# A change to a kernel

A Trainium2 kernel in raw Bass. Each change is traced through the code before it is run; then its result is given, and at the end why.

## The inputs

From the reference program:

~~~python
kernel_name = 'mk_flamingo_gated_d4_seqx_r8_c6f1cf'
~~~

The reference program's inputs, by name, type and shape:

~~~text
x: float32 [4, 256, 128]
ctx_1024: float32 [4, 256, 128]
mask_BxSxS2_bk0: bool [4, 256, 256]
g_xattn: float32 [4]
g_ffn: float32 [4]
L0_xattn_Wq: float32 [128, 128]
L0_xattn_Wk: float32 [128, 128]
L0_xattn_Wv: float32 [128, 128]
L0_xattn_Wo: float32 [128, 128]
L0_ffn_W_Q: float32 [128, 128]
L0_ffn_W_K: float32 [128, 128]
L0_ffn_W_O: float32 [128, 128]
L0_ffn_W_inv: float32 [128, 128]
L0_ffn_V_fwd: float32 [8, 128, 64]
L0_ffn_W_fwd: float32 [8, 128, 64]
L0_ffn_U_fwd: float32 [8, 128, 64]
L0_ffn_b_fwd: float32 [8, 128]
L0_ffn_V_inv: float32 [8, 128, 64]
L0_ffn_W_inv_exp: float32 [8, 128, 64]
L0_ffn_U_inv: float32 [8, 128, 64]
L0_ffn_b_inv: float32 [8, 128]
L0_ffn_router_w1: float32 [128, 128]
L0_ffn_router_b1: float32 [128]
L0_ffn_router_w2: float32 [8, 128]
L0_ffn_router_b2: float32 [8]
L0_ffn_alpha_bi: float32 []
L0_ffn_expert_bias: float32 [8]
L1_xattn_Wq: float32 [1024, 128]
L1_xattn_Wkv: float32 [2048, 128]
L1_xattn_Wo: float32 [128, 1024]
L1_xattn_nbias: float32 [1]
L1_ffn_centroids: float32 [8, 128]
L1_ffn_gamma: float32 [8, 128]
L1_ffn_beta: float32 [8, 128]
L1_ffn_W1: float32 [8, 512, 128]
L1_ffn_b1: float32 [8, 512]
L1_ffn_W2: float32 [8, 128, 512]
L1_ffn_b2: float32 [8, 128]
L2_ffn_kernel: float32 [128, 128]
L2_ffn_bias: float32 [128]
L2_ffn_a: float32 [128, 16]
L2_ffn_b: float32 [16, 128]
L3_xattn_ln_l_w: float32 [128]
L3_xattn_ln_l_b: float32 [128]
L3_xattn_ln_c_w: float32 [128]
L3_xattn_ln_c_b: float32 [128]
L3_xattn_Wq: float32 [128, 1024]
L3_xattn_Wkv: float32 [128, 2048]
L3_xattn_Wo: float32 [1024, 128]
L3_xattn_bo: float32 [128]
L3_ffn_gate_w: float32 [8, 128]
L3_ffn_gate_k: float32 [8, 128, 512]
L3_ffn_up_k: float32 [8, 128, 512]
L3_ffn_down_k: float32 [8, 512, 128]
L3_ffn_sh_gate: float32 [128, 256]
L3_ffn_sh_up: float32 [128, 256]
L3_ffn_sh_down: float32 [256, 128]
~~~

## The kernel

This version passes the check below. Parts that the changes do not touch are left out, as marked.

~~~python
from contextlib import ExitStack
import numpy as np
import concourse.bass as bass
from concourse import mybir
F32 = mybir.dt.float32
F32R = mybir.dt.float32r
U8 = mybir.dt.uint8
ALU = mybir.AluOpType
ACT = mybir.ActivationFunctionType
AX = mybir.AxisListType
P = 128
B, S, D = 4, 256, 128
T = B * S
NT = T // P
H = 16
HALF = 512
E = 8
BLK = 32
GH = P // BLK
NG = H // GH
DH8 = D // H
DH = 64
NQ = 4
QW = 4 * DH
NKT = 4
BIG = 3.0e38
EPS = 1e-5
IEPS = 1e-32
CLIP = 11.0
ROUND = 12582912.0
SMALL = {}
# ... lines 32 to 43 left out
W_A = 2 * P
W_F0 = 4 * P
W_B = 4 * QW
W_F1 = 1024
W_F3 = 1536
W_SH = 768
# ... lines 50 to 52 left out
        self.eng, self.sem = eng, sem
        self.base, self.i, self.per, self.local = 0, None, 0, 0
    def loop(self, i, per):
        self.i, self.per, self.local = i, per, 0
    def end(self, passes):
        assert self.local == self.per, (self.local, self.per)
        self.base += passes * self.per
        self.i, self.per, self.local = None, 0, 0
# ... lines 61 to 69 left out
    def step(self, ins):
        self.done(ins)
        self.wait()
class Signal:
    def __init__(self, sem, per, passes):
        self.sem, self.per, self.passes = sem, per, passes
    def at(self, call, i, k):
        return i * self.per + (call * self.per * self.passes + k)
def build(nc, x, ctx_tok, ctx_t, mask, small, wa0, wf0, wb1, wf1, wa2, wb3, wf3, out):
    stack = ExitStack()
    with stack:
        def sb(name, shape, dt=F32):
            return stack.enter_context(nc.sbuf_tensor(name, shape, dt))
        def sem(name):
            return stack.enter_context(nc.semaphore(name))
        sm = sb("small_operands", [P, N_SMALL])
        res = sb("residual", [P, NT, D])
        xn = sb("normed_tokens", [P, NT, D])
        xf = sb("normed_t", [P, T])
        xh = sb("normed_t_high", [P, T], F32R)
        xl = sb("normed_t_low", [P, T], F32R)
        out_t = sb("sublayer_out_t", [P, T])
        ctok = sb("context_tokens", [P, NT, D])
        ch = sb("context_t_high", [P, T], F32R)
        cl = sb("context_t_low", [P, T], F32R)
        gate = sb("tanh_gates", [P, 8])
        mask_u8 = sb("mask_bytes", [P, 2 * T], U8)
        w_floor_t = sb("score_floor", [P, 1])
        w_floor = w_floor_t[:, :]
# ... lines 99 to 104 left out
        raw_a = sb("raw_a", [P, E * W_F1])
        raw_b = sb("raw_b", [P, E * W_F3 + W_SH])
        RA0, RF0 = 0, NG * W_A
        RB3 = 0
        RB1, RA2, CAP = 0, NQ * W_B, NQ * W_B + NG * W_A
        cap = raw_b[:, CAP:CAP + B * 2 * S].rearrange("p (b k q) -> p b k q", b=B, k=2)
        NWF, NWR = 8192, 9472
        wf = sb("work", [P, NWF])
        wr = sb("work_split", [P, NWR], F32R)
        def col(name, a=0, n=None):
            at, width = SMALL[name]
            return sm[:, at + a:at + (width if n is None else a + n)]
        ident = col("ident")
        ps = stack.enter_context(nc.psum_tensor("banks", [P, 8, HALF], F32))
        def bank(i, n=1):
            return ps[:, i, :] if n == 1 else ps[:, i:i + n, :].rearrange("p a b -> p (a b)")
        def half(t, h):
            return t[:, h * HALF:(h + 1) * HALF]
        def mm3(o, w, m, start=True, stop=True):
            nc.tensor.matmul(o, w[0], m[0], start=start, stop=False)
            nc.tensor.matmul(o, w[0], m[1], start=False, stop=False)
            return nc.tensor.matmul(o, w[1], m[0], start=False, stop=stop)
        ld = {n: sem("loaded_" + n) for n in ("x", "ctx_t", "ctx_tok", "small", "mask", "a0", "f0", "b1", "f1", "a2", "b3", "f3")}
# ... lines 128 to 132 left out
        s_ve = sem("ln_variance_ready")
        s_pow = sem("ln_power_ready")
# ... lines 135 to 137 left out
        s_xs = sem("ln_half_split")
# ... lines 139 to 144 left out
        def signals(prefix, passes, **per):
            return {k: Signal(sem(f"{prefix}_{k}"), n, passes) for k, n in per.items()}
# ... lines 147 to 200 left out
        def back_dve(dve, order, r, n, signal=None):
            for h in range(2):
                dve.wait_ge(s_rt, 2 * r + h + 1)
                t = res[:, 4 * h:4 * h + 4, :].rearrange("p t d -> p (t d)")
                ins = nc.vector.scalar_tensor_tensor(out=t, in0=bank(6 + h), scalar=gate[:, n:n + 1], in1=t,
# ... lines 206 to 212 left out
        A = signals("a", NG, w=2, q=4, hi=4, y=4, km=8, v=2, mx=16, red=16, m2=2, mt=2, yf=2, s=8, p=8, pv=8,
                    raw=2, rt=2, att=2)
# ... lines 215 to 235 left out
        def small_pe(pe, c, m):
            def at(i, name, k):
                pe.wait_ge(A[name].sem, A[name].at(c, i, k))
            def project(i, x, k):
                h = x % 2
                at(i, "w", 2 * (x // 2) + 2)
                if k:
                    at(i, "y", 2 * x + 1)
                src = (half(ch, h), half(cl, h)) if k else (half(xh, h), half(xl, h))
                mm3(bank(5), (a_wh[:, k * P:(k + 1) * P], a_wl[:, k * P:(k + 1) * P]), src).then_inc(A["q"].sem, 1)
# ... lines 246 to 262 left out
            def scores(x, u):
                b, kb = 2 * (x % 2) + u // 2, u % 2
                for j in range(GH):
                    last = nc.tensor.matmul(ps[:, 2 * (u % 2) + j // 2, (j % 2) * S:(j % 2 + 1) * S],
                                            a_km[j][:, b * S + kb * P:b * S + (kb + 1) * P],
                                            a_yf[:, b * S:(b + 1) * S], start=True, stop=True)
                last.then_inc(A["s"].sem, 1)
            def values(i, x, u):
                if u == 0:
                    at(i, "v", x + 1)
                at(i, "p", 4 * x + u + 1)
                for j in range(GH):
                    last = nc.tensor.matmul(ps[BLK * j:BLK * (j + 1), 4, (u // 2) * S:(u // 2 + 1) * S],
                                            a_vg[:, 4 * (x % 2) + u, j, :], a_p[u % 2][:, j * S:(j + 1) * S],
                                            start=u % 2 == 0, stop=u % 2 == 1)
                last.then_inc(A["pv"].sem, 1)
# ... lines 279 to 323 left out
        def small_act(act, c):
# ... lines 325 to 330 left out
            def at(i, name, k):
                act.wait_ge(A[name].sem, A[name].at(c, i, k))
            def high(i, x, k, used=True):
                at(i, "q", 2 * x + k + 1)
                if used:
                    at(i, "y", 2 * (x - 1) + k + 1)
                nc.scalar.activation(half(a_hi, k), bank(5), ACT.Copy).then_inc(A["hi"].sem, 1)
            def value_tiles(i, x):
                t = slice(4 * (x % 2), 4 * (x % 2) + 4)
                nc.scalar.activation(a_vg[:, t, :, 0:DH8],
                                     vsrc[:, t, bass.ds((i + x // 2) * BLK, BLK)].rearrange("p t (j d) -> p t j d", j=GH),
                                     ACT.Copy).then_inc(A["v"].sem, 1)
# ... lines 343 to 352 left out
                nc.scalar.activation(half(a_raw, x % 2), bank(4), ACT.Copy).then_inc(A["raw"].sem, 1)
# ... lines 354 to 367 left out
        def small_weights(dve, c, i, raw, r0):
# ... lines 369 to 371 left out
            nc.vector.tensor_tensor(a_wl, wqk, a_wh.bitcast(F32), ALU.subtract).then_inc(A["w"].sem, 1)
        def small_dve(dve, order, c, raw, r0):
            def at(i, name, k):
                dve.wait_ge(A[name].sem, A[name].at(c, i, k))
            def stack(i, x, k):
                at(i, "hi", 2 * x + k + 1)
                nc.vector.scalar_tensor_tensor(out=half((a_y, a_ky)[k], x % 2), in0=half(a_hi, k).bitcast(F32),
                                               scalar=col(("lo_q", "lo_k")[k]), in1=bank(5),
                                               op0=ALU.mult, op1=ALU.add).then_inc(A["y"].sem, 1)
            def masked_keys(i, x, heads=range(GH)):
                at(i, "y", 2 * x + 2)
                for j in heads:
                    nc.vector.tensor_scalar(half(a_km[j], x % 2), half(a_ky, x % 2).bitcast(F32), col("one_rows"),
                                            col("head", j, 1), ALU.add, ALU.mult).then_inc(A["km"].sem, 1)
# ... lines 386 to 390 left out
            def minus(i, x):
# ... lines 392 to 397 left out
                nc.vector.tensor_tensor(lo.bitcast(F32R), nm, hi, ALU.subtract).then_inc(A["m2"].sem, 1)
# ... lines 399 to 402 left out
            def normalise(i, x):
                at(i, "rt", x + 1)
                h = x % 2
                sums = bank(5).rearrange("p (t j c) -> p t j c", t=4, j=GH)
                rec = a_rec[:, 4 * h:4 * h + 4, :]
                order.step(nc.vector.reciprocal(rec, sums[:, :, :, DH8]))
                nc.vector.tensor_tensor(
                    a_att[:, 4 * h:4 * h + 4, bass.ds(i * BLK, BLK)].rearrange("p t (j d) -> p t j d", j=GH),
                    sums[:, :, :, 0:DH8], rec.unsqueeze(3).to_broadcast((P, 4, GH, DH8)), ALU.mult)\
                    .then_inc(A["att"].sem, 1)
# ... lines 413 to 453 left out
        def small_out_pe(pe):
            pe.wait_ge(A["att"].sem, A["att"].at(0, NG, 0))
            for h in range(2):
                for t in range(4 * h, 4 * h + 4):
                    last = nc.tensor.transpose(ps[:, h, (t % 4) * P:(t % 4 + 1) * P], a_att[:, t, :], ident)
                last.then_inc(s_ot, 1)
            pe.wait_ge(s_oc, 2)
            tokens_pe(a_att_t, col("wo0"))
        def small_out_act(act):
# ... lines 463 to 706 stand in the diff
                s = src[:, 4 * h:4 * h + 4, :].rearrange("p t d -> p (t d)")
                order.done(nc.vector.scalar_tensor_tensor(out=r, in0=s, scalar=gate[:, n:n + 1], in1=r,
                                                          op0=ALU.mult, op1=ALU.add))
            order.wait()
        def pick_max(order, oh, s, t1, m):
# ... lines 712 to 719 left out
        def split_stack(order, w, at, last=False):
            hi, lo = stk[:, :, at:at + E], stk[:, :, at + E:at + 2 * E]
            order.step(nc.vector.tensor_copy(hi.bitcast(F32R), w))
            ins = nc.vector.tensor_tensor(lo.bitcast(F32R), w, hi, ALU.subtract)
            if last:
                ins.then_inc(s_st, 1)
# ... lines 726 to 735 left out
        def softmax_dve(dve, order, n):
            order.step(nc.vector.tensor_reduce(mcol, lg, AX.X, ALU.max))
            nc.vector.tensor_tensor(lg, lg, mcol.unsqueeze(2).to_broadcast((P, NT, E)), ALU.subtract).then_inc(s_lx, 1)
# ... lines 739 to 754 left out
        def stack_act(act, n, wt):
            act.wait_ge(s_sk, n + 1)
            nc.scalar.activation(wt[0:BLK, :], ps[0:BLK, 6:8, :].rearrange("p a b -> p (a b)"), ACT.Copy).then_inc(s_wt, 1)
        F = signals("f0", NKT, w=8, x=4, yw=4, xs=4, z=4, u=4, acc=4)
        s_fp, s_fh, s_fl, s_fc, s_fb, s_fo = [sem("f0_" + n) for n in ("product", "high", "low", "sums_split", "bias", "whole")]
# ... lines 760 to 774 left out
        def f0_pe(pe, m):
            pe.wait_ge(s_xs, 2 * m + 2)
            pe.wait_ge(s_fc, 1)
            src = {"x": (xh[:, :], xl[:, :]), "cum": f_ik, "q": f_q, "k": f_k, "iq": f_iq}
            low = {2: 1, 3: 2, 4: 1, 5: 3}
            for j, (w, s, _) in enumerate(f_steps):
                if j in low:
                    pe.wait_ge(s_fl, low[j])
# ... lines 783 to 794 left out
            with pe.Fori(0, NKT) as i:
                def at(name, k):
                    pe.wait_ge(F[name].sem, F[name].at(0, i, k))
                def products(n):
# ... lines 799 to 804 left out
                    mm3(bank(h), [v[:, 0:P] for v in f_vw[br]], [half(v, h) for v in q]).then_inc(F["x"].sem, 1)
# ... lines 806 to 819 left out
            pe.wait_ge(F["acc"].sem, F["acc"].at(0, NKT, 0))
# ... lines 821 to 825 left out
        def f0_act(act):
            for j, (_, _, dst) in enumerate(f_steps):
                act.wait_ge(s_fp, j + 1)
                if dst is None:
                    ins = nc.scalar.activation(f_h[j - 4], bank(2 * (j % 3), 2), ACT.Gelu, bias=col("rb1"))
                else:
                    ins = nc.scalar.activation(dst[0], bank(2 * (j % 3), 2), ACT.Copy)
# ... lines 833 to 841 left out
        def f0_dve(dve, order):
# ... lines 843 to 857 left out
            for br in range(2):
                dve.wait_ge(s_lg, br + 1)
                src = ps[:, 6 + br, 0:NT * E].rearrange("p (t e) -> p t e", t=NT)
# ... lines 861 to 872 left out
            with dve.Fori(0, NKT) as i:
                order.loop(i, 4)
                def at(name, k):
                    dve.wait_ge(F[name].sem, F[name].at(0, i, k))
# ... lines 877 to 894 left out
                def add(n):
                    h = n % 2
                    at("u", n + 1)
                    at("acc", max(0, n - 1))
                    nc.vector.tensor_tensor(half(out_t, h), half(out_t, h), bank(6 + h), ALU.add)\
                        .then_inc(F["acc"].sem, 1)
# ... lines 901 to 909 left out
            dve.wait_ge(F["acc"].sem, F["acc"].at(0, NKT, 0))
# ... lines 911 to 928 left out
        def f1_pe(pe, m):
# ... lines 930 to 949 left out
            def body(i, last_pass):
                def at(name, k):
                    pe.wait_ge(G[name].sem, G[name].at(0, i, k))
# ... lines 953 to 959 left out
                    last.then_inc(G["dn"].sem, 1)
# ... lines 961 to 973 left out
            pe.wait_ge(G["acc"].sem, G["acc"].at(0, PASSES, 0))
# ... lines 975 to 980 left out
                def at(name, k):
                    act.wait_ge(G[name].sem, G[name].at(0, i, k))
# ... lines 983 to 997 left out
            def body(i, last_pass):
                for n in range(4):
                    h = n % 2
                    pool.wait_ge(G["t"].sem, G["t"].at(0, i, n + 1))
                    pool.wait_ge(G["acc"].sem, G["acc"].at(0, i, max(0, n - 1)))
                    nc.gpsimd.tensor_tensor(half(out_t, h), half(out_t, h), g_t[h], ALU.add).then_inc(G["acc"].sem, 1)
            passes(pool, body)
        def f1_dve(dve, order):
# ... lines 1006 to 1037 left out
                    nc.vector.tensor_tensor(g_b1[s], g_shift[:, bass.ds(i * (2 * NF) + s * NF, NF)], expert("b1", NF), ALU.add)
# ... lines 1039 to 1042 left out
            def body(i, last_pass):
                def at(name, k):
                    dve.wait_ge(G[name].sem, G[name].at(0, i, k))
# ... lines 1046 to 1067 left out
                dve.wait_ge(G["dn"].sem, G["dn"].at(0, i, 4 * q + 4))
                dve.wait_ge(G["cc"].sem, G["cc"].at(0, i, s + 1))
                dve.wait_ge(G["acc"].sem, G["acc"].at(0, i, max(0, q - 1)))
# ... lines 1071 to 1107 left out
        def f3_pe(pe, m):
# ... lines 1109 to 1125 left out
            def body(i, last_pass, shared):
                steps = SHARED if shared else FULL
                def at(name, k):
                    pe.wait_ge(K[name].sem, K[name].at(0, i, k))
# ... lines 1130 to 1136 left out
                        .then_inc(K["dn"].sem, 1)
# ... lines 1138 to 1153 left out
            pe.wait_ge(K["acc"].sem, K["acc"].at(0, PASSES, 2))
            back_pe(pe)
        def f3_act(act):
            softmax_act(act, 3)
            stack_act(act, 2, k_wt)
            def body(i, shared):
                steps = SHARED if shared else FULL
                def at(name, k):
                    act.wait_ge(K[name].sem, K[name].at(0, i, k))
                def high(n):
                    at("a", n + 1)
                    at("dn", max(0, n - 1))
                    nc.scalar.activation(k_a[n % 2][0], k_af[n % 2], ACT.Copy).then_inc(K["ah"].sem, 1)
# ... lines 1167 to 1182 left out
        def f3_pool(pool):
            pool.wait_ge(s_wt, 3)
            def body(i, count):
                for n in range(count):
                    h = n % 2
                    pool.wait_ge(K["t"].sem, K["t"].at(0, i, n + 1))
                    pool.wait_ge(K["acc"].sem, K["acc"].at(0, i, max(0, n - 1)))
                    nc.gpsimd.tensor_tensor(half(out_t, h), half(out_t, h), k_t[h], ALU.add).then_inc(K["acc"].sem, 1)
# ... lines 1191 to 1193 left out
        def f3_dve(dve, order):
# ... lines 1195 to 1207 left out
            dve.wait_ge(ld["f3"], 16)
            def piece(i, s, k):
# ... lines 1210 to 1212 left out
                if k < 2:
                    ins = nc.vector.tensor_copy(hi[:, c], w[:, c])
                elif k < 4:
                    dve.wait_ge(K["w"].sem, K["w"].at(0, i, 5 * s + k - 1))
                    ins = nc.vector.tensor_tensor(lo[:, c], w[:, c], hi[:, c].bitcast(F32), ALU.subtract)
                else:
                    ins = nc.vector.tensor_copy(k_sel[s], sm[:, bass.ds(i * (2 * P) + (s * P + SMALL["sel_e"][0]), P)])
                ins.then_inc(K["w"].sem, 1)
            for k in range(5):
                piece(0, 0, k)
            def body(i, last_pass, shared):
                steps = SHARED if shared else FULL
                def at(name, k):
                    dve.wait_ge(K[name].sem, K[name].at(0, i, k))
                def low(n):
                    at("ah", n + 1)
                    at("dn", max(0, n - 1))
                    nc.vector.tensor_tensor(k_a[n % 2][1], k_af[n % 2], k_a[n % 2][0].bitcast(F32), ALU.subtract)\
                        .then_inc(K["al"].sem, 1)
                def weigh(q):
# ... lines 1233 to 1235 left out
                    if shared:
                        ins = nc.vector.tensor_copy(k_t[h], bank(4 + h))
                    else:
                        at("cc", q // 2 + 1)
                        ins = nc.vector.tensor_tensor(k_t[h], bank(4 + h), half(k_cw, h), ALU.mult)
                    ins.then_inc(K["t"].sem, 1)
                for n in range(len(steps)):
# ... lines 1243 to 1245 left out
                    nc.vector.tensor_tensor(k_af[n % 2], k_sg[n % 2], bank(2 + n % 2), ALU.mult).then_inc(K["a"].sem, 1)
                    if n >= 1:
                        low(n - 1)
                    if not shared:
# ... lines 1250 to 1252 left out
                        if 2 <= n % 8 <= 6:
# ... lines 1254 to 1261 left out
                            elif k < 2:
                                w = raw_b[:, E * W_F3:E * W_F3 + W_SH]
                                hi, lo = k_w[0][0][:, 0:W_SH], k_w[0][1][:, 0:W_SH]
                                if k == 0:
                                    ins = nc.vector.tensor_copy(hi, w)
                                else:
                                    dve.wait_ge(s_kw, 1)
                                    ins = nc.vector.tensor_tensor(lo, w, hi.bitcast(F32), ALU.subtract)
                                ins.then_inc(s_kw, 1)
# ... lines 1271 to 1278 left out
        def split_ctx(dve, order):
            dve.wait_ge(ld["ctx_t"], 16)
            order.step(nc.vector.tensor_copy(ch[:, :], out_t[:, :]))
            nc.vector.tensor_tensor(cl[:, :], out_t[:, :], ch[:, :].bitcast(F32), ALU.subtract).then_inc(s_ctx, 1)
        block = stack.enter_context(nc.Block())
        @block.sync
        def _(sp):
            def load(dst, src, name):
                sp.dma_start(dst, src).then_inc(ld[name], 16)
# ... lines 1288 to 1292 left out
            load(mask_u8[:, :], mask, "mask")
            load(raw_b[:, RB1:RB1 + NQ * W_B], wb1, "b1")
            load(ctok[:, :, :], ctx_tok, "ctx_tok")
            load(raw_b[:, RA2:RA2 + NG * W_A], wa2, "a2")
            sp.wait_ge(A["w"].sem, A["w"].at(0, NG, 0))
            sp.wait_ge(F["w"].sem, F["w"].at(0, NKT, 0))
# ... lines 1299 to 1306 stand in the diff
            sp.dma_start(out, res[:, :, :]).then_inc(s_out, 16)
            sp.wait_ge(s_out, 16)
        @block.gpsimd
        def _(pool):
            nc.gpsimd.memset(mhalf[:, :], -0.5).then_inc(s_init, 1)
            pool.wait_ge(s_init, 1)
            norm_pool(pool, 0)
            small_pool(pool, 0)
# ... lines 1315 to 1320 stand in the diff
            small_pool(pool, 1)
            norm_pool(pool, 4)
            norm_pool(pool, 5)
# ... lines 1324 to 1329 stand in the diff
        @block.scalar
        def _(act):
            act.wait_ge(ld["small"], 16)
            nc.scalar.activation(gate[:, :], col("gates"), ACT.Tanh).then_inc(s_gate, 1)
            norm_act(act, 0)
            act.wait_ge(s_vp, 1)
            nc.scalar.activation(a_vall, bank(0, 2), ACT.Copy).then_inc(s_va, 1)
# ... lines 1337 to 1353 left out
        def _(dve):
            order = Order(dve, s_dve)
            dve.wait_ge(ld["small"], 16)
            quant_dve_max(dve)
            dve.wait_ge(ld["x"], 16)
            norm_dve_tokens(dve, order, 0, res, xn)
            dve.wait_ge(ld["a0"], 16)
            small_weights(dve, 0, 0, raw_a, RA0)
            norm_dve_split(dve, order, 0, xh, xl)
# ... lines 1363 to 1382 stand in the diff
            norm_dve_split(dve, order, 3, xh, xl)
            f1_dve(dve, order)
            tokens_in(dve, order, 3, xn)
            back_dve(dve, order, 2, 3)
            norm_dve_tokens(dve, order, 4, res, xn)
            dve.wait_ge(ld["a2"], 16)
# ... lines 1389 to 1396 left out
            for h in range(2):
                dve.wait_ge(s_rt, 2 * 3 + h + 1)
                r = xn[:, 4 * h:4 * h + 4, :]
                order.done(nc.vector.tensor_tensor(r, bank(6 + h).rearrange("p (t d) -> p t d", t=4),
                                                   col("quant_bias").unsqueeze(1).to_broadcast((P, 4, D)), ALU.add))
            order.wait()
            tokens_in(dve, order, 5, xn)
            norm_dve_tokens(dve, order, 6, ctok, xn)
# ... lines 1405 to 1413 stand in the diff
            norm_dve_split(dve, order, 8, xh, xl)
            f3_dve(dve, order)
            back_dve(dve, order, 4, 7, s_res)
        @block.tensor
        def _(pe):
            pe.wait_ge(ld["small"], 16)
            norm_pe(pe, 0, 0)
            pe.wait_ge(ld["ctx_t"], 16)
            for t in range(NT):
                last = nc.tensor.matmul(ps[:, t // 4, (t % 4) * P:(t % 4 + 1) * P], out_t[:, t * P:(t + 1) * P],
                                        col("wv0"), start=True, stop=True)
            last.then_inc(s_vp, 1)
            pe.wait_ge(s_va, 1)
            pe.wait_ge(s_ctx, 1)
            small_pe(pe, 0, 0)
            small_out_pe(pe)
# ... lines 1430 to 1436 stand in the diff
            small_pe(pe, 1, 4)
            norm_pe(pe, 5, 5)
            quant_pe(pe)
            pe.wait_ge(s_xf, 2 * 5 + 2)
            pe.wait_ge(s_qw, 1)
# ... lines 1442 to 1448 stand in the diff
    return np.ascontiguousarray(a.reshape(NT, P, D).transpose(1, 0, 2))
def small_heads(wq, wk):
    a = np.zeros((P, NG, W_A), np.float32)
    for g in range(NG):
# ... lines 1453 to 1471 left out
def layout(v):
    f = np.float32
    sm = np.zeros((P, N_SMALL), f)
    def put(name, a, rows=slice(None)):
        at, width = SMALL[name]
# ... lines 1477 to 1548 left out
    arrays = dict(
        x=tokens_first(v["x"]), ctx_tok=tokens_first(c), ctx_t=np.ascontiguousarray(c.reshape(T, D).T),
        mask=np.ascontiguousarray(v["mask_BxSxS2_bk0"].reshape(B, S, 2, P).transpose(3, 0, 2, 1)).reshape(P, 2 * T),
# ... lines 1552 to 1561 left out
~~~

## The check

Each version is built for the chip and then run in the instruction-level simulator with its race detector on. The run must end, and the outputs must be finite and agree with the reference within bounds. A version can fail by a data race, a semaphore race, a deadlock, NaN or inf, wrong values, a read of memory that it has not written, or a refusal by the build. The simulator fills memory that was never written with NaN and refuses most reads of bytes that still belong to an earlier tile. The race detector takes semaphore waits and drains, with what follows from them, as order. Queue order serves between TensorE's matmuls and transposes, except in the row-tile case below; on another engine it does not order a compute instruction's write after an earlier compute instruction's read, whatever the distance. It also counts as data races, when nothing orders them, two engines on one PSUM bank and 32-partition quadrant, reads included; two matmuls from different row tiles of one tiling mode into one bank and quadrant; and two Pool instructions in which different Q7 cores both read or both write the same 16 partitions, the cores being counted from each operand's start partition. A wait on an engine's compute instruction covers its earlier compute instructions. Most reads of SBUF or PSUM bytes last written under another tensor's name are refused, padding included.

## Change 1, to the kernel above

~~~diff
--- before.py
+++ after.py
@@ -463,244 +463,290 @@
             for h in range(2):
                 act.wait_ge(s_ot, h + 1)
                 nc.scalar.activation(half(a_att_t, h), bank(h), ACT.Copy).then_inc(s_oc, 1)
-        W = signals("w", NQ, w=3, qk=8, eh=12, el=12, vp=4, va=4, s=8, y=8, p=8, ps=8, pv=8, pvc=4, dn=4,
+        W = signals("w", NQ, w=2, qk=8, eh=12, el=12, vp=4, va=4, s=8, y=8, p=8, ps=8, pv=8, pvc=4, dn=4,
                     rec=4, rb=4, at=4, o=4, acc=4)
-        s_winit = sem("w_cleared")
+        s_wcl, s_winit = sem("w_keys_cleared"), sem("w_cleared")
         w_q = (wr[:, 0:1024], wr[:, 1024:2048])
         w_k = [(wr[:, 2048 + 2048 * h:3072 + 2048 * h], wr[:, 3072 + 2048 * h:4096 + 2048 * h]) for h in range(2)]
         w_w = (wr[:, 6144:6912], wr[:, 6912:7680])
         w_v = wf[:, 0:2048].rearrange("p (t c) -> p t c", t=NT)
         w_p = [wf[:, 2048 + 1024 * k:3072 + 1024 * k] for k in range(3)]
         w_ps = [wf[:, 5120 + 512 * k:5632 + 512 * k] for k in range(2)]
-        w_pv, w_at, w_rec, w_wo = wf[:, 6144:6656], wf[:, 6656:7168], wf[:, 7168:7424], wf[:, 7424:7680]
+        w_pv, w_at, w_rec = wf[:, 6144:6656], wf[:, 6656:7168], wf[:, 7168:7424]
         w_den, w_ones = wf[:, 7680:7936], wf[:, 7936:7968]
-        def wide_pe(pe, c, m):
-            pe.wait_ge(s_xs, 2 * m + 2)
-            pe.wait_ge(s_winit, c + 1)
-            with pe.Fori(0, NQ) as i:
-                def at(name, k):
-                    pe.wait_ge(W[name].sem, W[name].at(c, i, k))
-                def project(k):
-                    p, h = k // 2, k % 2
-                    for n in range(2):
-                        at("el", 3 * (k - 1) + (1, 3)[n] if k else 0)
-                        w = [t[:, n * QW + p * P:n * QW + (p + 1) * P] for t in w_w]
-                        src = (half(ch, h), half(cl, h)) if n else (half(xh, h), half(xl, h))
-                        if k == 1:
-                            at("va", 3 + n)
-                        mm3(bank(6 + n), w, src).then_inc(W["qk"].sem, 1)
-                def scores(g):
-                    b = g % 4
-                    if b % 2 == 0:
-                        at("el", 3 * (g // 2) + 3)
-                    if g < 2:
-                        at("y", 0)
-                    else:
-                        at("y", g - 1)
+        def wide_passes(eng, body):
+            with eng.Fori(0, NQ - 1) as i:
+                body(i, True)
+            body(NQ - 1, False)
+        def wide_pe(pe, c, m, raw, r0):
+            def at(i, name, k):
+                pe.wait_ge(W[name].sem, W[name].at(c, i, k))
+            def project(i, k):
+                p, h = k // 2 % 2, k % 2
+                at(i, "w", 2 * (k // 4) + 2)
+                for n in range(2):
+                    w = [t[:, n * QW + p * P:n * QW + (p + 1) * P] for t in w_w]
+                    src = (half(ch, h), half(cl, h)) if n else (half(xh, h), half(xl, h))
+                    if n == 1 and k in (3, 4, 5):
+                        at(i, "el", 3 * k)
+                    mm3(bank(6 + n), w, src).then_inc(W["qk"].sem, 1)
+            def value_tiles(n):
+                for t in range(2):
+                    tile = slice((2 * (n % 4) + t) * P, (2 * (n % 4) + t + 1) * P)
+                    last = mm3(ps[:, 6 + n % 2, t * QW:(t + 1) * QW], (ch[:, tile], cl[:, tile]),
+                               [v[:, 2 * QW:3 * QW] for v in w_w])
+                last.then_inc(W["vp"].sem, 1)
+            def scores(i, g):
+                b = g % 4
+                if b % 2 == 0:
+                    at(i, "el", 3 * (g // 2) + 3)
+                if g >= 2:
+                    at(i, "y", g - 1)
+                for h in range(2):
+                    for kb in range(2):
+                        keys = slice(b * S + kb * P, b * S + (kb + 1) * P)
+                        last = mm3(ps[:, 2 * (g % 2) + h, kb * S:(kb + 1) * S], [t[:, keys] for t in w_k[h]],
+                                   [t[:, b * S:(b + 1) * S] for t in w_q])
+                last.then_inc(W["s"].sem, 1)
+            def values(i, g):
+                b, p = g % 4, g // 4
+                at(i, "p", g + 1)
+                if g == 0:
+                    at(i, "va", 4)
+                elif g % 2 == 0:
+                    at(i, "pvc", g // 2)
+                for kb in range(2):
                     for h in range(2):
-                        for kb in range(2):
-                            keys = slice(b * S + kb * P, b * S + (kb + 1) * P)
-                            last = mm3(ps[:, 2 * (g % 2) + h, kb * S:(kb + 1) * S], [t[:, keys] for t in w_k[h]],
-                                       [t[:, b * S:(b + 1) * S] for t in w_q])
-                    last.then_inc(W["s"].sem, 1)
-                def values(g):
-                    b, p = g % 4, g // 4
-                    at("p", g + 1)
-                    if g % 2 == 0:
-                        at("pvc", g // 2)
-                    for kb in range(2):
-                        for h in range(2):
-                            last = nc.tensor.matmul(ps[DH * h:DH * (h + 1), 4, (b % 2) * S:(b % 2 + 1) * S],
-                                                    w_v[:, 2 * b + kb, (2 * p + h) * DH:(2 * p + h + 1) * DH],
-                                                    w_p[g % 3][:, (2 * h + kb) * S:(2 * h + kb + 1) * S],
-                                                    start=kb == 0, stop=kb == 1)
-                    last.then_inc(W["pv"].sem, 1)
-                def denominators(k):
-                    at("at", k)
-                    at("ps", 2 * k + 2)
-                    for h in range(2):
-                        for b in range(2):
-                            r = BLK * (2 * h + b)
-                            last = nc.tensor.matmul(ps[r:r + BLK, 5, 0:S], w_ones, w_ps[b][:, h * S:(h + 1) * S],
-                                                    start=True, stop=True)
-                    last.then_inc(W["dn"].sem, 1)
-                def spread(k):
-                    at("rec", k + 1)
+                        last = nc.tensor.matmul(ps[DH * h:DH * (h + 1), 4, (b % 2) * S:(b % 2 + 1) * S],
+                                                w_v[:, 2 * b + kb, (2 * p + h) * DH:(2 * p + h + 1) * DH],
+                                                w_p[g % 3][:, (2 * h + kb) * S:(2 * h + kb + 1) * S],
+                                                start=kb == 0, stop=kb == 1)
+                last.then_inc(W["pv"].sem, 1)
+            def denominators(i, k):
+                if k:
+                    at(i, "at", k)
+                at(i, "ps", 2 * k + 2)
+                for h in range(2):
                     for b in range(2):
-                        last = nc.tensor.matmul(ps[:, 5, b * S:(b + 1) * S], col("spread", b * P, P), w_rec,
+                        r = BLK * (2 * h + b)
+                        last = nc.tensor.matmul(ps[r:r + BLK, 5, 0:S], w_ones, w_ps[b][:, h * S:(h + 1) * S],
                                                 start=True, stop=True)
-                    last.then_inc(W["rb"].sem, 1)
-                def output(k):
-                    at("at", k + 1)
-                    at("el", 10)
-                    at("acc", k)
-                    for t in range(4):
-                        last = nc.tensor.matmul(ps[:, 6, t * P:(t + 1) * P], w_at[:, t * P:(t + 1) * P],
-                                                w_wo[:, (k // 2) * P:(k // 2 + 1) * P], start=True, stop=True)
-                    last.then_inc(W["o"].sem, 1)
-                at("w", 3)
-                at("acc", 0)
-                project(0)
-                for n in range(4):
-                    if n < 2:
-                        at("el", (1, 3)[n])
-                    else:
-                        at("va", n - 1)
-                    for t in range(2):
-                        tile = slice((2 * n + t) * P, (2 * n + t + 1) * P)
-                        last = mm3(ps[:, 6 + n % 2, t * QW:(t + 1) * QW], (ch[:, tile], cl[:, tile]),
-                                   [v[:, 2 * QW:3 * QW] for v in w_w])
-                    last.then_inc(W["vp"].sem, 1)
-                project(1)
-                scores(0)
-                scores(1)
+                last.then_inc(W["dn"].sem, 1)
+            def spread(i, k):
+                at(i, "rec", k + 1)
+                for b in range(2):
+                    last = nc.tensor.matmul(ps[:, 5, b * S:(b + 1) * S], col("spread", b * P, P), w_rec,
+                                            start=True, stop=True)
+                last.then_inc(W["rb"].sem, 1)
+            def output(i, k):
+                at(i, "at", k + 1)
+                wo = raw[:, bass.ds(i * W_B + (r0 + 3 * QW + (k // 2) * P), P)]
+                for t in range(4):
+                    last = nc.tensor.matmul(ps[:, 6, t * P:(t + 1) * P], w_at[:, t * P:(t + 1) * P], wo,
+                                            start=True, stop=True)
+                last.then_inc(W["o"].sem, 1)
+            def body(i, ahead):
                 for g in range(8):
                     k = g // 2
-                    if g % 2 == 0 and k + 2 < 4:
-                        project(k + 2)
-                    if g == 0:
-                        at("va", 4)
-                    values(g)
-                    if g % 2 == 0 and k >= 1:
-                        spread(k - 1)
-                    if g + 2 < 8:
-                        scores(g + 2)
-                    if g % 2 == 1:
-                        denominators(k)
+                    values(i, g)
+                    if g + 2 < 8 or ahead:
+                        scores(i, g + 2)
+                    if g % 2 == 0:
                         if k >= 1:
-                            output(k - 1)
-                spread(3)
-                output(3)
+                            spread(i, k - 1)
+                        if k < 2 or ahead:
+                            at(i, "acc", (0, 0, 1, 2)[k])
+                            if k == 0:
+                                at(i, "va", 4)
+                            if k == 1:
+                                at(i, "el", 7)
+                            project(i, k + 2)
+                        if g == 6 and ahead:
+                            at(i, "el", 16)
+                            value_tiles(4)
+                    else:
+                        denominators(i, k)
+                        if k == 3 and ahead:
+                            at(i, "el", 18)
+                            value_tiles(5)
+                        if k == 1:
+                            at(i, "el", 10)
+                        elif k == 2:
+                            at(i, "acc", 1)
+                            if ahead:
+                                at(i, "el", 13)
+                        elif k == 3:
+                            at(i, "acc", 2)
+                            if ahead:
+                                at(i, "va", 5)
+                        if k >= 1:
+                            output(i, k - 1)
+                at(i, "acc", 3)
+                if ahead:
+                    value_tiles(6)
+                spread(i, 3)
+                if ahead:
+                    at(i, "va", 6)
+                    value_tiles(7)
+                    at(i, "va", 7)
+                output(i, 3)
+            pe.wait_ge(s_xs, 2 * m + 2)
+            project(0, 0)
+            for n in range(4):
+                if n < 2:
+                    at(0, "el", (1, 3)[n])
+                else:
+                    at(0, "va", n - 1)
+                value_tiles(n)
+            at(0, "va", 4)
+            project(0, 1)
+            pe.wait_ge(s_winit, c + 1)
+            scores(0, 0)
+            scores(0, 1)
+            at(0, "el", 6)
+            wide_passes(pe, body)
         def wide_act(act, c, func, bias):
-            with act.Fori(0, NQ) as i:
-                def at(name, k):
-                    act.wait_ge(W[name].sem, W[name].at(c, i, k))
-                def high(k):
-                    p, h = k // 2, k % 2
-                    at("s", max(0, 2 * k - 2))
-                    at("qk", 2 * k + 1)
-                    nc.scalar.activation(half(w_q[0], h), bank(6), ACT.Copy).then_inc(W["eh"].sem, 1)
-                    at("qk", 2 * k + 2)
-                    for j in range(2):
-                        rows = slice(DH * j, DH * (j + 1))
-                        nc.scalar.activation(half(w_k[j][0], h)[rows, :], ps[rows, 7, :], ACT.Copy)\
-                            .then_inc(W["eh"].sem, 1)
-                def sums(k):
-                    at("pv", 2 * k + 2)
-                    at("at", k)
-                    nc.scalar.activation(w_pv, bank(4), ACT.Copy).then_inc(W["pvc"].sem, 1)
-                high(0)
-                at("pv", 0)
-                for n in range(4):
-                    at("vp", n + 1)
-                    nc.scalar.activation(w_v[:, 2 * n:2 * n + 2, :].rearrange("p t c -> p (t c)"),
-                                         bank(6 + n % 2), ACT.Copy).then_inc(W["va"].sem, 1)
-                high(1)
+            def at(i, name, k):
+                act.wait_ge(W[name].sem, W[name].at(c, i, k))
+            def high(i, k):
+                h = k % 2
+                if k >= 2:
+                    at(i, "s", 2 * k - 2)
+                at(i, "qk", 2 * k + 1)
+                nc.scalar.activation(half(w_q[0], h), bank(6), ACT.Copy).then_inc(W["eh"].sem, 1)
+                at(i, "qk", 2 * k + 2)
+                for j in range(2):
+                    rows = slice(DH * j, DH * (j + 1))
+                    nc.scalar.activation(half(w_k[j][0], h)[rows, :], ps[rows, 7, :], ACT.Copy)\
+                        .then_inc(W["eh"].sem, 1)
+            def sums(i, k):
+                at(i, "pv", 2 * k + 2)
+                if k:
+                    at(i, "at", k)
+                nc.scalar.activation(w_pv, bank(4), ACT.Copy).then_inc(W["pvc"].sem, 1)
+            def value_tiles(i, n):
+                if n >= 4:
+                    at(i, "pv", 6 if n < 6 else 8)
+                at(i, "vp", n + 1)
+                m = n % 4
+                nc.scalar.activation(w_v[:, 2 * m:2 * m + 2, :].rearrange("p t c -> p (t c)"),
+                                     bank(6 + n % 2), ACT.Copy).then_inc(W["va"].sem, 1)
+            def body(i, ahead):
                 for g in range(8):
                     k = g // 2
-                    at("y", g + 1)
+                    at(i, "y", g + 1)
                     nc.scalar.activation(w_p[g % 3], w_p[g % 3], func, bias=bias, scale=0.125)\
                         .then_inc(W["p"].sem, 1)
-                    if g % 2 == 0 and k + 2 < 4:
-                        high(k + 2)
                     if g % 2 == 0 and k >= 1:
-                        sums(k - 1)
-                sums(3)
+                        sums(i, k - 1)
+                    if g % 2 == 1 and (k < 2 or ahead):
+                        high(i, k + 2)
+                if ahead:
+                    value_tiles(i, 4)
+                sums(i, 3)
+                if ahead:
+                    for n in range(5, 8):
+                        value_tiles(i, n)
+            high(0, 0)
+            for n in range(4):
+                value_tiles(0, n)
+            high(0, 1)
+            wide_passes(act, body)
+        def wide_pool_init(pool, c, n):
+            pool.wait_ge(s_pow, n + 1)
+            for j in range(2):
+                rows = slice(DH * (1 - j), DH * (2 - j))
+                for t in w_k[j]:
+                    nc.gpsimd.memset(t[rows, :].bitcast(F32), 0.0).then_inc(s_wcl, 1)
+                pool.wait_ge(s_wcl, 4 * c + 2 * (j + 1))
+            nc.gpsimd.memset(w_ones, 1.0).then_inc(s_winit, 1)
+            pool.wait_ge(s_winit, c + 1)
         def wide_pool(pool, c):
             with pool.Fori(0, NQ) as i:
                 for g in range(8):
                     pool.wait_ge(W["p"].sem, W["p"].at(c, i, g + 1))
-                    pool.wait_ge(W["dn"].sem, W["dn"].at(c, i, g // 2))
+                    if g >= 2:
+                        pool.wait_ge(W["dn"].sem, W["dn"].at(c, i, g // 2))
                     v = w_p[g % 3].rearrange("p (h k q) -> p h k q", h=2, k=2)
                     nc.gpsimd.tensor_tensor(w_ps[g % 2].rearrange("p (h q) -> p h q", h=2), v[:, :, 0, :],
                                             v[:, :, 1, :], ALU.add).then_inc(W["ps"].sem, 1)
-        def wide_dve(dve, order, c, raw, r0, loaded):
-            for j in range(2):
-                rows = slice(DH * (1 - j), DH * (2 - j))
-                for t in w_k[j]:
-                    nc.vector.memset(t[rows, :].bitcast(F32), 0.0)
-            nc.vector.memset(w_ones, 1.0).then_inc(s_winit, 1)
-            dve.wait_ge(s_winit, c + 1)
-            dve.wait_ge(loaded, 16)
-            with dve.Fori(0, NQ) as i:
-                order.loop(i, 4 if c == 0 else 0)
-                def at(name, k):
-                    dve.wait_ge(W[name].sem, W[name].at(c, i, k))
-                def low(k):
-                    h = k % 2
-                    at("eh", 3 * k + 1)
-                    nc.vector.tensor_tensor(half(w_q[1], h), bank(6), half(w_q[0], h).bitcast(F32), ALU.subtract)\
+        def wide_weights(dve, c, i, raw, r0):
+            qkv = raw[:, bass.ds(i * W_B + r0, 3 * QW)]
+            nc.vector.tensor_copy(w_w[0], qkv).then_inc(W["w"].sem, 1)
+            dve.wait_ge(W["w"].sem, W["w"].at(c, i, 1))
+            nc.vector.tensor_tensor(w_w[1], qkv, w_w[0].bitcast(F32), ALU.subtract).then_inc(W["w"].sem, 1)
+        def wide_dve(dve, order, c, raw, r0):
+            def at(i, name, k):
+                dve.wait_ge(W[name].sem, W[name].at(c, i, k))
+            def low(i, k):
+                h = k % 2
+                at(i, "eh", 3 * k + 1)
+                nc.vector.tensor_tensor(half(w_q[1], h), bank(6), half(w_q[0], h).bitcast(F32), ALU.subtract)\
+                    .then_inc(W["el"].sem, 1)
+                at(i, "eh", 3 * k + 3)
+                for j in range(2):
+                    rows = slice(DH * j, DH * (j + 1))
+                    nc.vector.tensor_tensor(half(w_k[j][1], h)[rows, :], ps[rows, 7, :],
+                                            half(w_k[j][0], h)[rows, :].bitcast(F32), ALU.subtract)\
                         .then_inc(W["el"].sem, 1)
-                    at("eh", 3 * k + 3)
-                    for j in range(2):
-                        rows = slice(DH * j, DH * (j + 1))
-                        nc.vector.tensor_tensor(half(w_k[j][1], h)[rows, :], ps[rows, 7, :],
-                                                half(w_k[j][0], h)[rows, :].bitcast(F32), ALU.subtract)\
-                            .then_inc(W["el"].sem, 1)
-                def bound(g):
-                    at("s", g + 1)
-                    if g < 3:
-                        at("pv", 0)
-                        at("ps", 0)
-                    else:
-                        at("pv", g - 2)
-                        at("ps", g - 2)
-                    v = w_p[g % 3].rearrange("p (h c) -> p h c", h=2)
-                    s = ps[:, 2 * (g % 2):2 * (g % 2) + 2, :]
-                    if c == 0:
-                        ins = nc.vector.scalar_tensor_tensor(
-                            out=v, in0=s, scalar=w_floor, op0=ALU.max, op1=ALU.min,
-                            in1=cap[:, g % 4, :, :].rearrange("p k q -> p (k q)").unsqueeze(1).to_broadcast((P, 2, HALF)))
-                    else:
-                        ins = nc.vector.tensor_scalar(v, s, -8.0 * CLIP, 8.0 * CLIP, ALU.max, ALU.min)
-                    ins.then_inc(W["y"].sem, 1)
-                def reciprocal(k):
-                    at("dn", k + 1)
-                    at("rb", k)
-                    if c == 0:
-                        order.step(nc.vector.tensor_scalar(w_den, ps[:, 5, 0:S], IEPS, None, ALU.add))
-                        nc.vector.reciprocal(w_rec, w_den).then_inc(W["rec"].sem, 1)
-                    else:
-                        nc.vector.reciprocal(w_rec, ps[:, 5, 0:S]).then_inc(W["rec"].sem, 1)
-                def normalise(k):
-                    at("rb", k + 1)
-                    at("pvc", k + 1)
-                    at("o", k)
-                    nc.vector.tensor_tensor(w_at, w_pv, bank(5), ALU.mult).then_inc(W["at"].sem, 1)
-                def add(k):
-                    at("o", k + 1)
-                    h = k % 2
-                    at("acc", max(0, k - 1))
-                    r = xn[:, 4 * h:4 * h + 4, :].rearrange("p t d -> p (t d)")
-                    nc.vector.tensor_tensor(r, r, bank(6), ALU.add).then_inc(W["acc"].sem, 1)
-                at("vp", 0)
-                at("qk", 0)
-                at("o", 0)
-                qkv = raw[:, bass.ds(i * W_B + r0, 3 * QW)]
-                nc.vector.tensor_copy(w_w[0], qkv).then_inc(W["w"].sem, 1)
-                nc.vector.tensor_copy(w_wo, raw[:, bass.ds(i * W_B + (r0 + 3 * QW), QW)]).then_inc(W["w"].sem, 1)
-                at("w", 1)
-                nc.vector.tensor_tensor(w_w[1], qkv, w_w[0].bitcast(F32), ALU.subtract).then_inc(W["w"].sem, 1)
-                at("s", 0)
-                low(0)
-                low(1)
-                bound(0)
-                bound(1)
-                low(2)
-                bound(2)
-                bound(3)
-                reciprocal(0)
-                low(3)
+            def bound(i, g):
+                at(i, "s", g + 1)
+                if g >= 3:
+                    at(i, "ps", g - 2 if g < 8 else g - 1)
+                v = w_p[g % 8 % 3].rearrange("p (h c) -> p h c", h=2)
+                s = ps[:, 2 * (g % 2):2 * (g % 2) + 2, :]
+                if c == 0:
+                    ins = nc.vector.scalar_tensor_tensor(
+                        out=v, in0=s, scalar=w_floor, op0=ALU.max, op1=ALU.min,
+                        in1=cap[:, g % 4, :, :].rearrange("p k q -> p (k q)").unsqueeze(1).to_broadcast((P, 2, HALF)))
+                else:
+                    ins = nc.vector.tensor_scalar(v, s, -8.0 * CLIP, 8.0 * CLIP, ALU.max, ALU.min)
+                ins.then_inc(W["y"].sem, 1)
+            def reciprocal(i, k):
+                at(i, "dn", k + 1)
+                if c == 0:
+                    order.step(nc.vector.tensor_scalar(w_den, ps[:, 5, 0:S], IEPS, None, ALU.add))
+                    nc.vector.reciprocal(w_rec, w_den).then_inc(W["rec"].sem, 1)
+                else:
+                    nc.vector.reciprocal(w_rec, ps[:, 5, 0:S]).then_inc(W["rec"].sem, 1)
+            def normalise(i, k):
+                at(i, "rb", k + 1)
+                at(i, "pvc", k + 1)
+                nc.vector.tensor_tensor(w_at, w_pv, bank(5), ALU.mult).then_inc(W["at"].sem, 1)
+            def add(i, k):
+                at(i, "o", k + 1)
+                at(i, "acc", k)
+                h = k % 2
+                r = xn[:, 4 * h:4 * h + 4, :].rearrange("p t d -> p (t d)")
+                nc.vector.tensor_tensor(r, r, bank(6), ALU.add).then_inc(W["acc"].sem, 1)
+            def body(i, ahead):
                 for k in range(4):
-                    if 2 * k + 4 < 8:
-                        bound(2 * k + 4)
-                    normalise(k)
-                    if 2 * k + 5 < 8:
-                        bound(2 * k + 5)
-                    if k < 3:
-                        reciprocal(k + 1)
-                    add(k)
-            order.end(NQ)
+                    if k < 3 or ahead:
+                        bound(i, 2 * k + 2)
+                    if k:
+                        normalise(i, k - 1)
+                    if k < 2 or ahead:
+                        low(i, k + 2)
+                    if k < 3 or ahead:
+                        bound(i, 2 * k + 3)
+                    if k == 1 and ahead:
+                        at(i, "qk", 8)
+                        wide_weights(dve, c, i + 1, raw, r0)
+                    reciprocal(i, k)
+                    if k:
+                        add(i, k - 1)
+                normalise(i, 3)
+                add(i, 3)
+            low(0, 0)
+            low(0, 1)
+            bound(0, 0)
+            bound(0, 1)
+            per = 4 if c == 0 else 0
+            with dve.Fori(0, NQ - 1) as i:
+                order.loop(i, per)
+                body(i, True)
+            order.end(NQ - 1)
+            body(NQ - 1, False)
         def tokens_in(dve, order, n, src):
             for h in range(2):
                 r = res[:, 4 * h:4 * h + 4, :].rearrange("p t d -> p (t d)")
@@ -1299,8 +1345,7 @@
             load(raw_a[:, :], wf1, "f1")
             sp.wait_ge(G["w"].sem, G["w"].at(0, PASSES, 0))
             load(raw_a[:, RB3:RB3 + NQ * W_B], wb3, "b3")
-            sp.wait_ge(W["w"].sem, W["w"].at(0, NQ, 0))
-            sp.wait_ge(W["y"].sem, W["y"].at(0, NQ, 0))
+            sp.wait_ge(W["acc"].sem, W["acc"].at(0, NQ, 0))
             sp.wait_ge(A["w"].sem, A["w"].at(1, NG, 0))
             load(raw_b[:, :], wf3, "f3")
             sp.wait_ge(s_res, 2)
@@ -1315,6 +1360,7 @@
             quant_pool(pool)
             norm_pool(pool, 1)
             norm_pool(pool, 2)
+            wide_pool_init(pool, 0, 2)
             wide_pool(pool, 0)
             norm_pool(pool, 3)
             f1_pool(pool)
@@ -1324,6 +1370,7 @@
             norm_pool(pool, 6)
             norm_pool(pool, 7)
             norm_pool(pool, 8)
+            wide_pool_init(pool, 1, 8)
             wide_pool(pool, 1)
             norm_pool(pool, 9)
             f3_pool(pool)
@@ -1363,20 +1410,22 @@
             split_ctx(dve, order)
             dve.wait_ge(s_gate, 1)
             small_dve(dve, order, 0, raw_a, RA0)
+            dve.wait_ge(ld["mask"], 16)
+            order.step(nc.vector.tensor_scalar(w_floor, col("nbias"), -8.0, None, ALU.mult))
+            flat_cap = raw_b[:, CAP:CAP + 2 * T]
+            order.step(nc.vector.tensor_scalar(flat_cap, mask_u8[:, :], -BIG, BIG, ALU.mult, ALU.add))
+            order.step(nc.vector.tensor_scalar(flat_cap, flat_cap, w_floor, None, ALU.add))
             back_dve(dve, order, 0, 0)
             norm_dve_tokens(dve, order, 1, res, xn)
             norm_dve_split(dve, order, 1, xh, xl)
             f0_dve(dve, order)
             back_dve(dve, order, 1, 1)
             norm_dve_tokens(dve, order, 2, res, xn)
+            dve.wait_ge(ld["b1"], 16)
+            wide_weights(dve, 0, 0, raw_b, RB1)
             norm_dve_split(dve, order, 2, xh, xl)
-            dve.wait_ge(ld["mask"], 16)
-            order.step(nc.vector.tensor_scalar(w_floor, col("nbias"), -8.0, None, ALU.mult))
-            flat_cap = raw_b[:, CAP:CAP + 2 * T]
-            order.step(nc.vector.tensor_scalar(flat_cap, mask_u8[:, :], -BIG, BIG, ALU.mult, ALU.add))
-            order.step(nc.vector.tensor_scalar(flat_cap, flat_cap, w_floor, None, ALU.add))
             order.step(nc.vector.memset(xn[:, :, :], 0.0))
-            wide_dve(dve, order, 0, raw_b, RB1, ld["b1"])
+            wide_dve(dve, order, 0, raw_b, RB1)
             dve.wait_ge(W["acc"].sem, W["acc"].at(0, NQ, 0))
             tokens_in(dve, order, 2, xn)
             norm_dve_tokens(dve, order, 3, res, xn)
@@ -1405,9 +1454,11 @@
             norm_dve_split(dve, order, 6, ch, cl)
             norm_dve_tokens(dve, order, 7, res, xn)
             norm_dve_tokens(dve, order, 8, xn, xn)
+            dve.wait_ge(ld["b3"], 16)
+            wide_weights(dve, 1, 0, raw_a, RB3)
             norm_dve_split(dve, order, 7, xh, xl)
             order.step(nc.vector.tensor_copy(xn[:, :, :], col("bo").unsqueeze(1).to_broadcast((P, NT, D))))
-            wide_dve(dve, order, 1, raw_a, RB3, ld["b3"])
+            wide_dve(dve, order, 1, raw_a, RB3)
             dve.wait_ge(W["acc"].sem, W["acc"].at(1, NQ, 0))
             tokens_in(dve, order, 6, xn)
             norm_dve_tokens(dve, order, 9, res, xn)
@@ -1430,7 +1481,7 @@
             norm_pe(pe, 1, 1)
             f0_pe(pe, 1)
             norm_pe(pe, 2, 2)
-            wide_pe(pe, 0, 2)
+            wide_pe(pe, 0, 2, raw_b, RB1)
             norm_pe(pe, 3, 3)
             f1_pe(pe, 3)
             norm_pe(pe, 4, 4)
@@ -1442,7 +1493,7 @@
             tokens_pe(xf, q_w[:, :])
             norm_pe(pe, 6, 6)
             norm_pe(pe, 8, 7)
-            wide_pe(pe, 1, 7)
+            wide_pe(pe, 1, 7, raw_a, RB3)
             norm_pe(pe, 9, 8)
             f3_pe(pe, 8)
 def tokens_first(a):
~~~

### Trace

1. Hunks in diff order.
 - `W`: `w=3` becomes `w=2`; semaphore `s_wcl` is added; `w_wo` is dropped.
 - `wide_pe`, `wide_act`, `wide_dve`: software-pipelined over `NQ - 1` looped trips plus a peeled one. Prologues are added, several waits are dropped, and wo is read directly from `raw`.
 - `wide_pool_init`: Pool memsets of `w_k` and `w_ones`. `wide_pool` drops the `dn` wait for g<2.
 - `wide_weights`: split out and called one trip ahead.
 - SP: the load of f3 waits for `acc` instead of `w` and `y`.
 - DVE main: the cap computation moves before `back_dve(0,0)`; the first `wide_weights` call moves before `norm_dve_split`.
 - PE main: passes `raw, r0`.

2. Do increments over a call equal 4×per?
 - `w`: 2 + 3·2 = 8. `qk`: 4 + 3·8 + 4 = 32. `el` and `eh`: 6 + 36 + 6 = 48. `vp` and `va`: 4 + 12 = 16. `s` and `y`: 2 + 24 + 6 = 32.
 - `o`, `acc`, `at`, `rec`, `rb`, `dn` and `pvc` are 4 per trip; `p`, `ps` and `pv` are 8.
 - All match `at`, so call 1 starts at the right base. `order.loop(i, 4)` sees four `order.step` per looped body when c=0, and `order.end(NQ - 1)` adds 12. The counts agree.

3. Bank 6 (project n=0, even value tiles, output) on PE, first trip.
 - project(0); el 1; tiles 0; va 1; tiles 2; va 4; project(1); el 6.
 - In the body: project(2) after acc 0 and va 4; project(3) after el 7; output(0) after el 10; project(4) after acc 1; output(1) after el 13; project(5) after acc 2; tiles 4 after el 16; output(2) after va 5; tiles 6 after acc 3; output(3) after va 7.
 - Next trip, project(2) waits acc 0, which is the previous add(3). Every writer has its last reader's count before it.
 - Last trip: output(0) el 10, output(1) acc 1, output(2) acc 2, output(3) acc 3. Closed.

4. Bank 7. project(3), (4) and (5) wait `el` 9, 12 and 15 at n=1. Tiles 5 wait el 18 and tiles 7 wait va 6. project(2) of the next trip waits va 4, the old 8. ACT and DVE do not read one bank together: `low` waits eh 3k+1, then 3k+3.

5. Banks 4 and 5. `values` at g=0 has no `pvc` wait; does the previous sums(3) still read bank 4? The wait va 4 of the next trip is value_tiles(7), which ACT executes after sums(3), and a wait covers earlier ones. For bank 5, denominators(0) drops its `at` wait, but output(3) waited `at` 4 before it on PE. spread waits `rec`, and denominators k≥1 wait `at` k.

6. `w_p` slots with `pv` waits removed.
 - bound(3) refills slot 0. It waits s 4; scores(3) is issued after values(1), and the Trainium skill's TensorE page says matmuls complete in program order, so values(0) is done. ps 1 covers Pool.
 - bound(8): slot 0, last used by g=6; s 9 follows values(6), and ps 7 covers Pool's g=6.
 - bound(9): slot 1, g=7; s 10 follows values(7), and ps 8.
 - bound(2) of the next trip: slot 2, g=5, covered by the earlier ps 7.
 Closed.

7. Dropped waits for other SBUF buffers.
 - `w_at`: normalise(k) lost `o` k, but add(k-1), which waits o k, precedes it on DVE; normalise(0) follows the previous add(3).
 - `w_pv`: sums(0) lost its wait, but ACT has waited y 3 of the trip, and bound(2) follows normalise(3) on DVE.
 - `w_rec`: reciprocal(k) waits dn k+1; that denominators follows spread(k-1) on PE.
 - `w_den`: normalise(k-1) waited `rb`, which implies the earlier reciprocal finished.
 - `w_ps`: Pool g=0 of the next trip waits `p` 1. ACT produced it after waiting vp 8, which PE signals after denominators(3).
 - `w_v`: tiles 4 and 5 wait pv 6 (b=0,1 done), tiles 6 and 7 wait pv 8.
 - `w_q`, `w_k`: high(k) waits s 2k-2. For k=4 that is s 6, so the first half's readers are done; those scores had waited `el`, so `low`'s reads are done too.

8. `w_w` one trip ahead. DVE waits qk 8, which is project(3); this trip's value tiles lie before it on PE. project(4) waits w 4, the next trip's pair. The copy over `w_w[0]` after the earlier subtract's read is ordered, since project waited for that subtract.

9. Is there a cycle? A first trip on paper: bound(2) needs s 3, which needs p 1, el 6 and y 1.
 - low(2) needs project(2), issued after scores(2). bound(4) needs values(2): p 3 and pvc 1, both available.
 - low(3) needs project(3): el 7 and 9, from low(2). add(0) needs output(0): el 10.
 - low(4) needs project(4): acc 1 and w 4, both earlier on DVE. add(1) needs el 13, from low(4).
 - bound(8) needs values(6) and el 15; low(5) needs acc 2, from add(1). bound(9) needs el 16, values(7) and y 8.
 - add(2) needs va 5 and el 18. normalise(3) needs rec 4 and pvc 4. add(3) needs va 7.
 - ACT's sums(3) needs only pv 8 and at 3.
 Each need lies earlier on its engine. The looped trip closes the same way.

10. Pool init. Could memsets at start partition 64 clash with other Q7 cores? Core 0 then writes partitions 64–79, which core 4 writes in a full-width op. The Trainium skill's GPSIMD page says consecutive Pool instructions are no barrier between cores. `pool.wait_ge(s_pow, n + 1)` precedes, `s_wcl` 2 then 4 (6 then 8 in call 1) separates the row groups and the following `w_ones` memset, and `s_winit` separates what follows. PE waits `s_winit` before scores. The memset rows are disjoint from those written by `high` and `low`. The lines of `norm_pool` are left out; that `s_pow` rises once per norm is consistent with the index but unseen. By that pow, DVE has passed `back_dve(1,1)` or the quant output, so earlier readers of the work buffers are through.

11. Moved code and SP. The cap occupies 5120–7168 of `raw_b`; b1 is at 0–4096 and a2 at 4096–5120, so they are disjoint. The mask load is queued before b1 and before the SP waits shown. PE's wo read of `raw` is ordered behind the DMA through `w` and `at`. The f3 load over `raw_b` waits acc 16, after the last output(3). wo is fp32 as a moving operand, the same dtype as the old `w_wo`, with a register offset. Whether norm scratch shares `wr` 2048–7680 or `wf` 7936–7968 lies in left-out lines.

12. Weighing: no printed line leaves an access open and no cycle appears. The riskiest new access is `bound(8)` refilling a `w_p` slot without a `pv` wait; s 9 after values(6), with ps 7, closes it. What remains is unseen norm scratch and `s_pow` counting. The forecast is a pass.

Verdict before the run: it passes the check (chance of passing: 83 in 100).

### Result

The version passed the check.

## Why change 1 passed

A near version failed with a data race:

~~~text
RaceCondition: Serialization hazard (Pool instruction with Q7 core 4 writing SBUF partitions 64-79 then Pool instruction with Q7 core 0 writing SBUF partitions 64-79): the earlier instruction is Pool instruction #15 and engine Pool is only synchronized with Pool instructions through #14 when the current instruction issues; two Q7 cores both reading, or both writing, the same 16 SBUF partitions at the same time can corrupt data and hang the Pool engine (seen on trn2 hardware). Make the Pool engine wait for the earlier instruction's completion before it issues the current one.
Earlier instruction:
[cut]
~~~

From that version to this one:

~~~diff
--- before.py
+++ after.py
@@ -466,5 +466,5 @@
         W = signals("w", NQ, w=2, qk=8, eh=12, el=12, vp=4, va=4, s=8, y=8, p=8, ps=8, pv=8, pvc=4, dn=4,
                     rec=4, rb=4, at=4, o=4, acc=4)
-        s_winit = sem("w_cleared")
+        s_wcl, s_winit = sem("w_keys_cleared"), sem("w_cleared")
         w_q = (wr[:, 0:1024], wr[:, 1024:2048])
         w_k = [(wr[:, 2048 + 2048 * h:3072 + 2048 * h], wr[:, 3072 + 2048 * h:4096 + 2048 * h]) for h in range(2)]
@@ -653,10 +653,13 @@
             high(0, 1)
             wide_passes(act, body)
-        def wide_pool_init(pool):
+        def wide_pool_init(pool, c, n):
+            pool.wait_ge(s_pow, n + 1)
             for j in range(2):
                 rows = slice(DH * (1 - j), DH * (2 - j))
                 for t in w_k[j]:
-                    nc.gpsimd.memset(t[rows, :].bitcast(F32), 0.0)
+                    nc.gpsimd.memset(t[rows, :].bitcast(F32), 0.0).then_inc(s_wcl, 1)
+                pool.wait_ge(s_wcl, 4 * c + 2 * (j + 1))
             nc.gpsimd.memset(w_ones, 1.0).then_inc(s_winit, 1)
+            pool.wait_ge(s_winit, c + 1)
         def wide_pool(pool, c):
             with pool.Fori(0, NQ) as i:
@@ -1358,5 +1361,5 @@
             norm_pool(pool, 1)
             norm_pool(pool, 2)
-            wide_pool_init(pool)
+            wide_pool_init(pool, 0, 2)
             wide_pool(pool, 0)
             norm_pool(pool, 3)
@@ -1368,5 +1371,5 @@
             norm_pool(pool, 7)
             norm_pool(pool, 8)
-            wide_pool_init(pool)
+            wide_pool_init(pool, 1, 8)
             wide_pool(pool, 1)
             norm_pool(pool, 9)
~~~

The riskiest place is `wide_pool_init`. It clears `rows = slice(DH * (1 - j), DH * (2 - j))`; at j=0 that is partitions 64–127. Counted from the operand's start, core 0 writes 64–79 there, while in a Pool write starting at partition 0 core 4 writes 64–79.

In the near version nothing in `wide_pool_init` waited. The message reports core 4, then core 0, on partitions 64–79, with Pool synchronized only through #14. The later instruction is therefore a start-64 memset. The earlier one, #15, is cut; it is likely the last `norm_pool` write before the call. `pool.wait_ge(s_pow, n + 1)` now precedes the memsets, with arguments `(0, 2)` and `(1, 8)`.

The same clash exists in the opposite order: the j=0 memsets, then `nc.gpsimd.memset(w_ones, 1.0)`, where core 4 writes 64–79 if that operand starts at 0, as its declaration shows. `pool.wait_ge(s_wcl, 4 * c + 2 * (j + 1))` orders that pair: 2 then 4 in call 0, 6 then 8 in call 1. No run shows that pair failing alone (not run).

The deciding rule, two cores both writing the same 16 partitions without a completion wait, comes from the message.

On a chip. No chip run of this version is shown, and a pass in the simulator leaves that open.

The trace in hindsight. The forecast was right. Step 10 decided it: it named core 0 against core 4 on partitions 64–79 and the `s_pow`, `s_wcl` and `s_winit` waits, which are the lines the near version lacked. Recounted: `el` 6 + 36 + 6 = 48, `s` 2 + 24 + 6 = 32, `w` 2 + 6 = 8, cap 5120–7168. Steps 10 and 11 rested on left-out lines: that `s_pow` rises once per norm, and whether norm scratch shares `wr` or `wf`. The pass shows that neither doubt led to a fault the check reports; it does not show what those lines hold.

To carry over. When Pool instructions with operands starting at different partitions are added, map the Q7 cores from each start and look for a completion wait or an explicit drain between any two where different cores both read or both write the same 16 partitions, including the Pool instruction just before the new block.
